# Quantised cross-product residual block followed by layer norm and gated low-rank experts

A Trainium2 kernel in raw Bass, and a series of changes to it. Each change is traced through the code, then its result is given.

The kernel walks T = B * MT row tiles of 128 rows. ACT and DVE quantise x and the context into `q1` and `q2`, PE transposes `q1` into `q1T` through PSUM and multiplies, and row and column sums, added to `xs` separately from the product, correct it for the zero points. Each tile is then normalised, transposed, split into high and low parts and multiplied by the transposed base and gate weights, and a softmax with a learned threshold weights the low-rank experts. Each engine has its own instruction block, and only counting semaphores order them: `flipped` counts PE transposes and sums in the order of the list `flips`, while `q2_ready`, `prod_ready`, `x1_part` and `out_part` count chunks, products and finished pieces of `xs`. The eight PSUM banks are shared by hand, with `flip_bank` waiting for the reader of the last flip placed in a bank before PE flips into it again.

## The inputs

The reference program's inputs, by name, type and shape:

~~~text
x: float32 [2, 512, 1024]
ctx_4096: float32 [2, 1024, 1024]
g_xattn: float32 [1]
g_ffn: float32 [1]
L0_xattn_x1_scale: float32 [1]
L0_xattn_x1_zp: float32 [1]
L0_xattn_x2_scale: float32 [1]
L0_xattn_x2_zp: float32 [1]
L0_ffn_W_base: float32 [1024, 1024]
L0_ffn_b_base: float32 [1024]
L0_ffn_W_gate: float32 [8, 1024]
L0_ffn_W_thr: float32 [1024]
L0_ffn_b_thr: float32 [1]
L0_ffn_A_w: float32 [8, 16, 1024]
L0_ffn_B_w: float32 [8, 1024, 16]
~~~

## The kernel

This version passes the check below. Parts that the changes do not touch are left out, as marked.

~~~python
from contextlib import ExitStack
import concourse.bass as bass
from concourse import mybir
F32 = mybir.dt.float32
F32R = mybir.dt.float32r
BF16 = mybir.dt.bfloat16
FP16 = mybir.dt.float16
U8 = mybir.dt.uint8
ALU = mybir.AluOpType
ACT = mybir.ActivationFunctionType
AX = mybir.AxisListType
P = 128
CENTRE = 128.0
EPS = 1e-5
SCALING = 2.0
MAX_THRESHOLD = 0.125
def gated_block(nc, x, ctx_in, g_x, g_f, x1_scale, x1_zp, x2_scale, x2_zp,
                W_base, b_base, W_gate, W_thr, b_thr, A_w, B_w, out):
    B, S, D = x.shape
    O = W_base.shape[0]
    E, R, _ = A_w.shape
    assert E * R == P and O == D
    KT = D // P
    MT = S // P
    T = B * MT
    H = 512
    NH = D // H
    KH = KT // NH
    CPH = KT // 2
    CPB = NH * CPH
    G = P + E + 1
    GP = G + G % 2
    WC = GP + O
    NP = 3
# ... lines 35 to 37 left out
    NS = 6
    NW = 2
    NU = 3
    A1_AFTER = 3
    WH = O // P // NH
    OWN_W = 4
# ... lines 44 to 51 left out
    for t in range(T):
# ... lines 53 to 55 left out
            flips += late[3:12]
        if t + 1 < T:
            flips += [("ln", t + 1, 0), ("ln", t + 1, 1)]
        flips += [("hw", t, 0)]
        if t == 0:
            flips += late[12:]
        if t + 2 == A1_AFTER:
            flips += [("q1", MT), ("q1", MT + 1)]
        if t + 1 == A1_AFTER:
            flips += [("q1", MT + 2), ("q1", MT + 3)]
    flip_no = {key: n for n, key in enumerate(flips)}
    flip_bank_of, before_in_bank, last_in_bank = {}, {}, {}
    n_alternate = 0
    for n, key in enumerate(flips):
        if key in early:
            i = (5, 0, 7, 6, 5, 0, 6)[early.index(key)]
        elif key in late:
            i = (5, 3, 7, 4, 5, 3, 4, 5, 3, 4, 5, 3, 4, 5)[late.index(key)]
        elif key[0] == "q1" and key[1] >= MT:
            i = (1, 2, 5, 4)[key[1] - MT]
        else:
            i = 6 + n_alternate % 2
            n_alternate += 1
        flip_bank_of[key] = i
        before_in_bank[key] = last_in_bank.get(i)
        last_in_bank[i] = key
# ... lines 82 to 92 left out
    with es:
        def sb(name, shape, dt=F32):
            return es.enter_context(nc.sbuf_tensor(name, shape, dt))
        def sem(name):
            return es.enter_context(nc.semaphore(name))
# ... lines 98 to 124 left out
        with nc.sbuf_tensor("landing", [P, KT * WC + 2 * O + 4 * D], F32) as landing:
# ... lines 126 to 137 left out
        def home(key):
            return own_home[key] if key in own_home else ring[:, slot_of[key], :]
        bank = [es.enter_context(nc.psum_tensor(f"bank{i}", [P, H], F32)) for i in range(8)]
# ... lines 141 to 167 left out
        q1_ready = sem("q1_ready")
        ctx_affine = sem("ctx_affine")
        q2_ready = sem("q2_ready")
        flipped = sem("flipped")
        flip_hi = sem("flip_hi")
        col_added = sem("col_added")
        flip_read = sem("flip_read")
        q1T_copied = sem("q1T_copied")
        prod_ready = sem("prod_ready")
        x1_part = sem("x1_part")
        cols_scaled = sem("cols_scaled")
        cols_added = sem("cols_added")
        row_added = sem("row_added")
        ln_ready = sem("ln_ready")
        g_ready = sem("g_ready")
# ... lines 183 to 192 left out
        def source(key):
            kind, n = key
            dst = home(key)
            if kind == "ctx":
                b, h, k2 = n // CPB, n % CPB // CPH, n % CPH
                src = ctx_in[b, 2 * k2 * P:2 * (k2 + 1) * P, h * H:(h + 1) * H].rearrange("(k p) n -> p k n", p=P)
                return dst.rearrange("p (k n) -> p k n", k=2), src
            if kind == "A":
                return dst, A_w.rearrange("e r d -> (e r) d")
            if kind == "W":
                return dst, W_base[n * P:(n + 1) * P, :]
            if kind == "B":
                return (dst.rearrange("p (e c) -> p e c", e=E),
                        B_w.rearrange("e (p j) r -> p e (j r)", p=P))
        @block.sync
        def _(sp):
            def load_x(t):
                b, m = t // MT, t % MT
                sp.dma_start(xs[:, t, :], x[b, m * P:(m + 1) * P, :]).then_inc(x_loaded[t], 16)
            def load_own(key):
                dst, src = source(key)
                sp.dma_start(dst, src).then_inc(own_loaded[key], 16)
            def load(n):
                key = chunks[n]
                if n >= NS:
                    old = chunks[n - NS]
                    if old[0] == "ctx":
                        sp.wait_ge(ctx_affine, old[1] + 1)
                    elif old[0] == "B":
                        sp.wait_ge(b_regrouped, 1)
                    else:
                        last = (old[0], old[1], 0 if old[0] == "gates" else 1)
                        sp.wait_ge(flipped, flip_no[last] + 1)
                s = slot_of[key]
                if key[0] == "gates":
                    sp.dma_start(ring[0:E, s, :], W_gate).then_inc(slot_loaded[s], 16)
                    sp.dma_start(ring[E:E + 1, s, :], W_thr.rearrange("(a d) -> a d", a=1)).then_inc(gates_loaded, 16)
                else:
                    dst, src = source(key)
                    sp.dma_start(dst, src).then_inc(slot_loaded[s], 16)
            for t in range(MT):
                load_x(t)
            for c in range(CPB):
                load_own(("ctx", c))
            for n in range(NS):
                load(n)
            for o in range(OWN_W, O // P):
# ... lines 240 to 242 left out
            load(NS)
            sp.dma_start(tb[:, :], b_base.rearrange("(a d) -> a d", a=1).to_broadcast([P, O])).then_inc(s_bias, 16)
            load_x(MT + 2)
            load_x(MT + 3)
            for n in range(NS + 1, len(chunks)):
                load(n)
            for t in range(T):
                b, m = t // MT, t % MT
                if t < T - 1:
                    sp.wait_ge(out_part, NP * (t + 1))
                    sp.dma_start(out[b, m * P:(m + 1) * P, :], xs[:, t, :]).then_inc(s_stored, 16)
                else:
                    for i, (_, c, n) in enumerate(outp):
                        sp.wait_ge(out_part, NP * t + i + 1)
                        sp.dma_start(out[b, m * P:(m + 1) * P, c:c + n], xs[:, t, c:c + n]).then_inc(s_stored, 16)
            sp.wait_ge(s_stored, 16 * (T - 1 + NP))
        def arrived(eng, key):
            if key in own_home:
                eng.wait_ge(own_loaded[key], 16)
                return
            eng.wait_ge(slot_loaded[slot_of[key]], 16 * turn_of[key])
# ... lines 264 to 281 left out
        def prod_bank(h, m):
            return ((3, 4, 5, 0), (1, 2, 3, 4))[h][m]
        @block.gpsimd
        def _(pool):
            n_step = [0]
            def link(ins):
                n_step[0] += 1
                ins.then_inc(pool_step, 1)
                pool.wait_ge(pool_step, n_step[0])
            nc.gpsimd.memset(ones_row[:, :], 1.0).then_inc(ones_ready, 1)
            link(nc.gpsimd.memset(idf[:, :], 0.0))
            link(nc.gpsimd.affine_select(out=idf[:, :], in_=idf[:, :], compare_op=ALU.not_equal, fill=1.0,
                                         base=0, pattern=[[-1, P]], channel_multiplier=1))
            nc.gpsimd.tensor_copy(idb[:, :], idf[:, :]).then_inc(s_ident, 1)
            nc.gpsimd.memset(ones_b[:, :], 1.0).then_inc(s_ident, 1)
            nc.gpsimd.memset(ones_h[:, :], 1.0).then_inc(s_ident, 1)
            link(nc.gpsimd.memset(mhalf[:, :], -0.5))
            if GP > G:
                nc.gpsimd.memset(WTh[:, :, G:GP].bitcast(F32), 0.0).then_inc(s_ident, 1)
                nc.gpsimd.memset(WTl[:, :, G:GP].bitcast(F32), 0.0).then_inc(s_ident, 1)
            def ln_coefs(i, t):
                pool.wait_ge(moments[i], 2 * (t + 1))
                ve, y, c, scale, bias = [cf[:, i, t, n:n + 1] for n in range(5)]
                if i == 0:
                    link(nc.gpsimd.tensor_tensor(y, ve, mhalf[:, :], ALU.pow))
                    if t == 0:
                        pool.wait_ge(s_recip, 1)
                    link(nc.gpsimd.tensor_tensor(scale, y, R1, ALU.mult))
                    nc.gpsimd.tensor_scalar(bias, c, scale, Z1, ALU.mult, ALU.add).then_inc(coefs[i], 1)
                else:
                    link(nc.gpsimd.tensor_tensor(scale, ve, mhalf[:, :], ALU.pow))
                    nc.gpsimd.tensor_tensor(bias, c, scale, ALU.mult).then_inc(coefs[i], 1)
            n_add = [0]
            def sum_k(c):
                b, h, k2 = c // CPB, c % CPB // CPH, c % CPH
                pool.wait_ge(q2_ready, c + 1)
                tiles = [q2[:, 2 * k2 + i, h * H:(h + 1) * H] for i in range(2)]
                if k2 == 0:
                    nc.gpsimd.tensor_tensor(colacc[:, h, :], tiles[0], tiles[1], ALU.add).then_inc(col_added, 1)
                    n_add[0] += 1
                else:
                    for tile in tiles:
                        pool.wait_ge(col_added, n_add[0])
                        nc.gpsimd.tensor_tensor(colacc[:, h, :], colacc[:, h, :], tile, ALU.add).then_inc(col_added, 1)
                        n_add[0] += 1
            def add_columns(batch):
                pool.wait_ge(q1_affine, (batch + 1) * MT)
                for b, h, m in [c for c in col_adds if c[0] == batch]:
                    pool.wait_ge(cols_scaled, col_sums.index(("cols", b, h)) + 1)
                    if h == 0:
                        pool.wait_ge(x1_part, b * NH * MT + m + 1)
                    part = xs[:, b * MT + m, h * H:(h + 1) * H]
                    nc.gpsimd.tensor_tensor(part, part, colbc[:, h * H:(h + 1) * H], ALU.add).then_inc(cols_added, 1)
                    if (b, h, m) in ((0, 0, 2), (1, 1, 3)):
                        ln_coefs(1, b * MT)
            def add_bias(t):
                pool.wait_ge(row_added, t + 1)
                nc.gpsimd.tensor_tensor(xs[:, t, :], xs[:, t, :], tb[:, :], ALU.add).then_inc(xb_ready, 1)
            for m in range(MT):
                ln_coefs(0, m)
# ... lines 342 to 345 left out
            ln_coefs(0, MT + 1)
            pool.wait_ge(bias_scaled, 1)
            for t in range(T):
                if t == A1_AFTER:
# ... lines 350 to 364 left out
        def _(act):
# ... lines 366 to 369 left out
            def affine_q1(t):
                if t >= 2:
                    act.wait_ge(q1_ready, t - 1)
                act.wait_ge(coefs[0], t + 1)
                nc.scalar.activation(q1u[:, t % 2, :], xs[:, t, :], ACT.Identity, bias=cf[:, 0, t, 4:5],
                                     scale=cf[:, 0, t, 3:4]).then_inc(q1_affine, 1)
            def affine_ctx(c):
                arrived(act, ("ctx", c))
                s = home(("ctx", c))
                if c >= NU:
                    act.wait_ge(q2_ready, c - NU + 1)
                nc.scalar.activation(q2u[:, c % NU, :], s, ACT.Identity, bias=Z2, scale=R2).then_inc(ctx_affine, 1)
            def add_row_term(t):
                if t % MT == 0:
                    act.wait_ge(flip_read, read_no["rows", t // MT] + 1)
                act.wait_ge(ln_ready, t + 1)
                nc.scalar.activation(xs[:, t, :], xs[:, t, :], ACT.Identity, bias=rt[:, t:t + 1],
                                     scale=1.0).then_inc(row_added, 1)
            def scale_columns(b, h):
                act.wait_ge(flipped, flip_no["cols", b, h] + 1)
                act.wait_ge(s_const, 1)
                nc.scalar.activation(colbc[:, h * H:(h + 1) * H], bank[flip_bank_of["cols", b, h]][:, :],
                                     ACT.Identity, scale=D1C).then_inc(cols_scaled, 1)
            def split_hi(key):
                act.wait_ge(flipped, flip_no[key] + 1)
                if key[0] == "ln" and key[1] >= 2:
                    act.wait_ge(base_part, NP * (key[1] - 1))
                if key[0] == "hw" and key[1]:
                    act.wait_ge(base_part, NP * key[1])
                src, hi, _ = split_views(key)
                nc.scalar.copy(hi, src).then_inc(flip_hi, 1)
            def normalise(t):
                if t >= NW:
                    act.wait_ge(flipped, flip_no["ln", t - NW, 1] + 1)
                w = work[:, t % NW, :]
                act.wait_ge(coefs[1], t + 1)
                nc.scalar.activation(w, xs[:, t, :], ACT.Identity, bias=cf[:, 1, t, 4:5],
                                     scale=cf[:, 1, t, 3:4]).then_inc(ln_ready, 1)
            def gate_exps(t):
                j = t % 2
                g = bank[3 * j]
                act.wait_ge(g_ready, t + 1)
                act.wait_ge(max_ready, t + 1)
                nc.scalar.activation(gt[:, j, 2:3], g[:, G - 1:G], ACT.Exp, bias=NBT, scale=-1.0).then_inc(exp_ready, 1)
                nc.scalar.activation(gt[:, j, 8:8 + E], g[:, P:P + E], ACT.Exp, bias=gt[:, j, 1:2],
                                     accum_out=gt[:, j, 4:5]).then_inc(exp_ready, 1)
            act.wait_ge(scales_spread, 1)
            nc.scalar.copy(prm[:, 0:4], bank[1][:, 256:260]).then_inc(scales_copied, 1)
            affine_q1(0)
            affine_q1(1)
            act.wait_ge(s_recip, 2)
            affine_ctx(0)
            affine_q1(2)
            affine_ctx(1)
            affine_q1(3)
            affine_ctx(2)
            act.wait_ge(params_spread, 1)
            nc.scalar.copy(prm[:, 4:7], bank[2][:, 0:3]).then_inc(s_prm, 1)
            act.wait_ge(s_prm, 1)
            nc.scalar.activation(TGX, GX, ACT.Tanh).then_inc(s_tanh, 1)
            nc.scalar.activation(TGF, GF, ACT.Tanh).then_inc(s_tanh, 1)
            for c in range(3, CPB):
                affine_ctx(c)
            scale_columns(0, 0)
# ... lines 434 to 440 left out
            for key in late[7:10]:
                split_hi(key)
            act.wait_ge(s_bias, 16)
            nc.scalar.activation(tb[:, :], tb[:, :], ACT.Identity, scale=TGF).then_inc(bias_scaled, 1)
            for t in range(T):
                if t + 1 == MT:
                    normalise(MT)
                if t == 0:
                    arrived(act, ("B", 0))
                    act.wait_ge(cols_added, NH * MT - len(own_col_adds))
                    act.wait_ge(x1_part, NH * MT)
                    nc.scalar.activation(colbc[:, :].rearrange("p (j e r) -> p e j r", j=8, e=E),
                                         ring[:, slot_of["B", 0], :].rearrange("p (e j r) -> p e j r", e=E, j=8),
# ... lines 454 to 456 left out
                if t == 0:
                    for key in late[10:12]:
                        split_hi(key)
                if t + 1 < T:
                    split_hi(("ln", t + 1, 0))
                    split_hi(("ln", t + 1, 1))
                split_hi(("hw", t, 0))
                if t == 0:
                    for key in late[12:]:
                        split_hi(key)
                if t + 2 < T and t + 2 != MT:
                    normalise(t + 2)
                if t + 3 == A1_AFTER:
# ... lines 470 to 486 left out
        def _(dve):
            n_step = [0]
            def link(ins):
                n_step[0] += 1
                ins.then_inc(dve_step, 1)
                dve.wait_ge(dve_step, n_step[0])
            def step(ins):
                n_step[0] += 1
                ins.then_inc(dve_step, 1)
            def copy_q1T(t):
                m = t % MT
                dve.wait_ge(flipped, flip_no["q1", t] + 1)
                if t == MT:
                    dve.wait_ge(prod_ready, NH * MT)
                nc.vector.tensor_copy(q1T[:, :, m * P:(m + 1) * P],
                                      bank[flip_bank_of["q1", t]][:, :].bitcast(BF16).rearrange("p (k c) -> p k c", k=KT)
                                      ).then_inc(q1T_copied, 1)
            def half_stats(i, t, h):
                b, m = t // MT, t % MT
                if i == 0:
                    dve.wait_ge(x_loaded[t], 16)
                else:
                    dve.wait_ge(x1_part, (b * NH + h) * MT + m + 1)
                    if (b, h, m) not in own_col_adds:
                        dve.wait_ge(cols_added, col_adds.index((b, h, m)) + 1)
                nc.vector.bn_stats(st[:, t, h, :], xs[:, t, h * H:(h + 1) * H]).then_inc(dve_step, 1)
                n_step[0] += 1
            def ln_moments(i, t, halves=range(NH)):
                for h in halves:
                    half_stats(i, t, h)
                ln_inputs(i, t)
            def ln_inputs(i, t):
                dve.wait_ge(dve_step, n_step[0])
                mean, var = mv[:, i, t, 0:1], mv[:, i, t, 1:2]
                link(nc.vector.bn_aggr(mv[:, i, t, :], st[:, t, :, :].rearrange("p a b -> p (a b)")))
                nc.vector.tensor_scalar(cf[:, i, t, 0:1], var, EPS, None, ALU.add).then_inc(moments[i], 1)
                nc.vector.tensor_scalar(cf[:, i, t, 2:3], mean, -1.0, None, ALU.mult).then_inc(moments[i], 1)
            def round_q1(t):
                dve.wait_ge(q1_affine, t + 1)
                if t >= 2:
                    dve.wait_ge(flipped, flip_no["q1", t - 2] + 1)
                nc.vector.tensor_scalar(q1[:, t % 2, :], q1u[:, t % 2, :], -CENTRE, None, ALU.add).then_inc(q1_ready, 1)
            def round_ctx(c):
                b, h, k2 = c // CPB, c % CPB // CPH, c % CPH
                dve.wait_ge(ctx_affine, c + 1)
                q = q2[:, 2 * k2:2 * k2 + 2, h * H:(h + 1) * H]
                if b:
                    dve.wait_ge(prod_ready, NH * MT)
                nc.vector.tensor_scalar(q, q2u[:, c % NU, :].rearrange("p (k n) -> p k n", k=2),
                                        -CENTRE, None, ALU.add).then_inc(q2_ready, 1)
            def row_term(b):
                dve.wait_ge(flipped, flip_no["rows", b] + 1)
                nc.vector.tensor_scalar(rt[:, b * MT:(b + 1) * MT], bank[flip_bank_of["rows", b]][:, 0:MT], RROW, BROW,
                                        ALU.mult, ALU.add).then_inc(flip_read, 1)
            def add_product(b, h, m):
                n = (b * NH + h) * MT + m
                dve.wait_ge(prod_ready, n + 1)
                if h and (b, h, m) not in own_col_adds:
                    dve.wait_ge(cols_added, col_adds.index((b, h, m)) + 1)
                part = xs[:, b * MT + m, h * H:(h + 1) * H]
                nc.vector.scalar_tensor_tensor(out=part, in0=bank[prod_bank(h, m)][:, :], scalar=CA, in1=part,
                                               op0=ALU.mult, op1=ALU.add).then_inc(x1_part, 1)
            def add_column(b, h, m):
                dve.wait_ge(cols_scaled, col_sums.index(("cols", b, h)) + 1)
                if h == 0:
                    dve.wait_ge(x1_part, b * NH * MT + m + 1)
                part = xs[:, b * MT + m, h * H:(h + 1) * H]
                link(nc.vector.tensor_tensor(part, part, colbc[:, h * H:(h + 1) * H], ALU.add))
            def split_lo(key):
                dve.wait_ge(flip_hi, split_no[key] + 1)
                src, hi, lo = split_views(key)
                nc.vector.tensor_tensor(lo, src, hi.bitcast(F32), ALU.subtract).then_inc(flip_read, 1)
            def gate_max(t):
                j = t % 2
                dve.wait_ge(g_ready, t + 1)
                nc.vector.tensor_reduce(gt[:, j, 1:2], bank[3 * j][:, P:P + E], AX.X, ALU.max,
                                        negate=True).then_inc(max_ready, 1)
            def gate_weights(t):
                j = t % 2
                g = gt[:, j, :]
                dve.wait_ge(exp_ready, 2 * t + 1)
                link(nc.vector.tensor_scalar(g[:, 3:4], g[:, 2:3], 1.0, 1.0 / MAX_THRESHOLD, ALU.add, ALU.mult))
                dve.wait_ge(exp_ready, 2 * (t + 1))
                link(nc.vector.reciprocal(g[:, 5:7], g[:, 3:5]))
                link(nc.vector.scalar_tensor_tensor(out=g[:, 16:16 + E], in0=g[:, 8:8 + E], scalar=g[:, 6:7],
                                                    in1=g[:, 5:6].to_broadcast([P, E]),
                                                    op0=ALU.mult, op1=ALU.subtract))
                link(nc.vector.tensor_scalar(g[:, 24:24 + E], g[:, 16:16 + E], 0.0, 0.0, ALU.max, ALU.add,
                                             accum_out=g[:, 32:33]))
                link(nc.vector.tensor_scalar(g[:, 33:34], g[:, 32:33], 0.0, g[:, 32:33], ALU.is_equal, ALU.add))
                link(nc.vector.reciprocal(g[:, 34:35], g[:, 33:34]))
                if t:
                    dve.wait_ge(flipped, flip_no["hw", t - 1, 0] + 1)
                nc.vector.scalar_tensor_tensor(out=hw[:, :].rearrange("p (e r) -> p e r", e=E),
                                               in0=bank[3 * j][:, 0:P].rearrange("p (e r) -> p e r", e=E),
                                               scalar=g[:, 34:35],
                                               in1=g[:, 24:24 + E].unsqueeze(2).to_broadcast([P, E, R]),
                                               op0=ALU.mult, op1=ALU.mult).then_inc(hw_ready, 1)
            def finish(t):
                j = t % 2
                dve.wait_ge(xb_ready, t + 1)
                for i, (a, c, n) in enumerate(outp):
                    dve.wait_ge(base_part, NP * t + i + 1)
                    part = xs[:, t, c:c + n]
                    nc.vector.scalar_tensor_tensor(out=part, in0=bank[3 * j + i][:, a:a + n], scalar=TGF, in1=part,
                                                   op0=ALU.mult, op1=ALU.add).then_inc(out_part, 1)
            ln_moments(0, 0)
            ln_moments(0, 1)
            dve.wait_ge(scales_copied, 1)
            nc.vector.reciprocal(R1, S1).then_inc(s_recip, 1)
            nc.vector.reciprocal(R2, S2).then_inc(s_recip, 1)
# ... lines 598 to 604 left out
            round_q1(2)
            round_ctx(1)
            copy_q1T(2)
            round_q1(3)
            round_ctx(2)
            copy_q1T(3)
            link(nc.vector.tensor_scalar(D1, Z1, -1.0, CENTRE, ALU.mult, ALU.add))
            link(nc.vector.tensor_scalar(D2, Z2, -1.0, CENTRE, ALU.mult, ALU.add))
            link(nc.vector.tensor_tensor(SS, S1, S2, ALU.mult))
            dve.wait_ge(s_tanh, 2)
            link(nc.vector.tensor_tensor(CA, SS, TGX, ALU.mult))
            nc.vector.tensor_tensor(D1C, CA, D1, ALU.mult).then_inc(s_const, 1)
            dve.wait_ge(s_const, 1)
            link(nc.vector.tensor_tensor(RROW, CA, D2, ALU.mult))
            link(nc.vector.tensor_tensor(Z1D, RROW, D1, ALU.mult))
            link(nc.vector.tensor_scalar(BROW, Z1D, float(D), None, ALU.mult))
            round_ctx(3)
            row_term(0)
            for c in range(4, CPB):
                round_ctx(c)
            link(nc.vector.tensor_scalar(NBT, BT_, -1.0, None, ALU.mult))
            for m in range(MT):
                add_product(0, 0, m)
            add_column(0, 0, 0)
            half_stats(1, 0, 0)
            add_column(0, 1, 0)
            add_product(0, 1, 0)
# ... lines 632 to 643 left out
            for key in late[:3]:
                split_lo(key)
            ln_moments(1, 1)
            for key in late[3:10]:
                split_lo(key)
            for t in range(T):
                if t + 1 == A1_AFTER:
                    copy_q1T(MT)
                    copy_q1T(MT + 1)
                gate_max(t)
                gate_weights(t)
                if t == 0:
                    for key in late[10:12]:
                        split_lo(key)
                if t + 1 < T:
# ... lines 659 to 679 left out
                    round_ctx(CPB + 2)
                if t + 1 == A1_AFTER:
                    round_q1(MT + 3)
                    round_ctx(CPB + 3)
                    round_ctx(CPB + 4)
                    round_ctx(CPB + 5)
                    copy_q1T(MT + 2)
                    copy_q1T(MT + 3)
                finish(t)
                if t + 2 == A1_AFTER:
                    round_q1(MT + 2)
                if t + 1 == A1_AFTER:
                    round_ctx(CPB + 6)
                    row_term(1)
# ... lines 694 to 704 left out
        def _(pe):
            mm = nc.tensor.matmul
            def flip_bank(key):
                old = before_in_bank[key]
                if old and old in copy_no:
                    pe.wait_ge(q1T_copied, copy_no[old] + 1)
                elif old in col_sums:
                    pe.wait_ge(cols_scaled, col_sums.index(old) + 1)
                elif old:
                    pe.wait_ge(flip_read, read_no[old] + 1)
                return bank[flip_bank_of[key]]
            def flip_q1(t):
                pe.wait_ge(q1_ready, t + 1)
                pb = flip_bank(("q1", t))[:, :].bitcast(BF16)
                for k in range(KT):
                    ins = nc.tensor.transpose(pb[:, k * P:(k + 1) * P], q1[:, t % 2, k * P:(k + 1) * P], idb[:, :])
                ins.then_inc(flipped, 1)
            def row_sums(b):
                pe.wait_ge(q1T_copied, (b + 1) * MT)
                pb = flip_bank(("rows", b))
                for m in range(MT):
                    for k in range(KT):
                        ins = mm(pb[:, m:m + 1], q1T[:, k, m * P:(m + 1) * P], ones_b[:, 0:1],
                                 start=(k == 0), stop=(k == KT - 1))
                ins.then_inc(flipped, 1)
            def product_step(h, m, k):
                return mm(bank[prod_bank(h, m)][:, :], q1T[:, k, m * P:(m + 1) * P],
                          q2[:, k, h * H:(h + 1) * H], start=(k == 0), stop=(k == KT - 1))
            def product_chunk(k2, tiles):
                pe.wait_ge(q2_ready, k2 + 1)
                for m in tiles:
                    pe.wait_ge(q1T_copied, m + 1)
                    for k in (2 * k2, 2 * k2 + 1):
                        ins = product_step(0, m, k)
                    if k == KT - 1:
                        ins.then_inc(prod_ready, 1)
            def first_half(after_chunk):
                b = 1
                for k2 in range(CPH):
                    pe.wait_ge(q2_ready, b * NH * CPH + k2 + 1)
                    for m in range(MT):
                        if k2 == 0:
                            pe.wait_ge(q1T_copied, b * MT + (1 if m == 0 else MT))
                        if k2 == 0 and m == 3:
                            pe.wait_ge(out_part, NP * (A1_AFTER - 1) + 1)
                        for k in (2 * k2, 2 * k2 + 1):
                            ins = product_step(0, m, k)
                        if k == KT - 1:
                            ins.then_inc(prod_ready, 1)
                    if k2 in after_chunk:
                        after_chunk[k2]()
            def second_half(b, after_tile):
                for k2 in range(CPH):
                    pe.wait_ge(q2_ready, (b * NH + 1) * CPH + k2 + 1)
                    if b == 0:
                        column_step(1, k2)
                    for m in range(2):
                        for k in (2 * k2, 2 * k2 + 1):
                            ins = product_step(1, m, k)
                        if k == KT - 1:
                            ins.then_inc(prod_ready, 1)
                    if k2 == 2 and 0 in after_tile:
                        after_tile[0]()
                for m in range(1, MT):
                    if m >= 2:
                        pe.wait_ge(x1_part, b * NH * MT + m - 1)
                        for k in range(KT):
                            ins = product_step(1, m, k)
                        ins.then_inc(prod_ready, 1)
                    if m in after_tile:
                        after_tile[m]()
            def column_step(h, k2):
                pb = flip_bank(("cols", 0, h)) if k2 == 0 else bank[flip_bank_of["cols", 0, h]]
                pe.wait_ge(q2_ready, h * CPH + k2 + 1)
                for k in (2 * k2, 2 * k2 + 1):
                    ins = mm(pb[:, :], ones_b[:, :], q2[:, k, h * H:(h + 1) * H], start=(k == 0), stop=(k == KT - 1))
                if k2 == CPH - 1:
                    ins.then_inc(flipped, 1)
            def column_sums(h):
                pb = flip_bank(("cols", 1, h))
                pe.wait_ge(col_added, (h + 1) * (KT - 1))
                mm(pb[:, :], ones_h[:, :], colacc[:, h, :], start=True, stop=True).then_inc(flipped, 1)
            def flip_weight(key):
                if key[0] == "gates":
                    flip_gates()
                elif key[0] == "B":
                    flip_B(key[2])
                else:
                    flip_weights(*key)
            def flip_weights(kind, n, i):
                pb = flip_bank((kind, n, i))
                s = home((kind, n))
                if i == 0:
                    arrived(pe, (kind, n))
                for k in range(KH):
                    ins = nc.tensor.transpose(pb[:, k * P:(k + 1) * P], s[:, (i * KH + k) * P:(i * KH + k + 1) * P],
                                              idf[:, :])
                ins.then_inc(flipped, 1)
            def flip_gates():
                arrived(pe, ("gates", 0))
                pe.wait_ge(gates_loaded, 16)
                pb = flip_bank(("gates", 0, 0))
                for k in range(KT):
                    ins = nc.tensor.transpose(pb[:, k * 16:k * 16 + E + 1],
                                              ring[0:E + 1, slot_of["gates", 0], k * P:(k + 1) * P],
                                              idf[0:E + 1, 0:E + 1])
                ins.then_inc(flipped, 1)
            def flip_B(i):
                pb = flip_bank(("B", 0, i))
                pe.wait_ge(b_regrouped, 1)
                for j in range(4):
                    ins = nc.tensor.transpose(pb[:, j * P:(j + 1) * P], colbc[:, (4 * i + j) * P:(4 * i + j + 1) * P],
                                              idf[:, :])
                ins.then_inc(flipped, 1)
            def flip_ln(t):
                pe.wait_ge(ln_ready, t + 1)
                s = work[:, t % NW, :]
                for i in range(NH):
                    pb = flip_bank(("ln", t, i))
                    for k in range(KH):
                        ins = nc.tensor.transpose(pb[:, k * P:(k + 1) * P],
                                                  s[:, (i * KH + k) * P:(i * KH + k + 1) * P], idf[:, :])
                    ins.then_inc(flipped, 1)
            def combined(t, i, weights=(), middle=None):
                j = t % 2
                a, b = piece[i]
                o = bank[3 * j + i][:, 0:b - a]
                weights = list(weights)
                for k in range(KT):
                    hi, lo = lnTh[:, j, k * P:(k + 1) * P], lnTl[:, j, k * P:(k + 1) * P]
                    mm(o, hi, WTh[:, k, a:b], start=(k == 0), stop=False, skip_group_check=True)
                    mm(o, hi, WTl[:, k, a:b], start=False, stop=False, skip_group_check=True)
                    ins = mm(o, lo, WTh[:, k, a:b], start=False, stop=(k == KT - 1), skip_group_check=True)
                    if weights and k == 1:
                        pe.wait_ge(x1_part, NH * MT)
                    if weights and k:
                        flip_weight(weights.pop(0))
                    if middle and k == KT // 2:
                        middle()
                if i == 0:
                    ins.then_inc(g_ready, 1)
            def flip_hw(t):
                pe.wait_ge(hw_ready, t + 1)
                pb = flip_bank(("hw", t, 0))
                nc.tensor.transpose(pb[:, 0:P], hw[:, :], idf[:, :]).then_inc(flipped, 1)
            def moe(t, pieces):
                j = t % 2
                pe.wait_ge(flip_read, read_no[late[-1] if t == 0 else ("hw", t, 0)] + 1)
                hi, lo = hwTh[:, :], hwTl[:, :]
                for i in pieces:
                    a, c, n = outp[i]
                    o = bank[3 * j + i][:, a:a + n]
                    mm(o, hi, BTh[:, c:c + n], start=False, stop=False, skip_group_check=True)
                    mm(o, hi, BTl[:, c:c + n], start=False, stop=False, skip_group_check=True)
                    mm(o, lo, BTh[:, c:c + n], start=False, stop=True, skip_group_check=True).then_inc(base_part, 1)
            def keep_busy(n):
                for _ in range(n):
                    mm(bank[1][:, 0:P], idb[:, :], idb[:, :], start=True, stop=True)
            def flip_early(a, b):
                pe.wait_ge(x1_part, MT)
                for key in early[a:b]:
                    flip_weight(key)
            pe.wait_ge(ones_ready, 1)
            pe.wait_ge(s_scales, 4 * 16)
            mm(bank[1][:, 256:260], ones_row[:, :], prow[:, 0:4], start=True, stop=True).then_inc(scales_spread, 1)
            pe.wait_ge(s_param, 3 * 16)
            mm(bank[2][:, 0:3], ones_row[:, :], prow[:, 4:7], start=True, stop=True).then_inc(params_spread, 1)
            pe.wait_ge(s_ident, 3 + 2 * (GP > G))
            pe.wait_ge(coefs[0], 1)
# ... lines 874 to 879 left out
            flip_q1(2)
            product_chunk(1, (0, 1))
            flip_q1(3)
            product_chunk(0, (2, 3))
            row_sums(0)
            product_chunk(1, (2, 3))
            for k2 in range(CPH):
                column_step(0, k2)
                if k2 >= 2:
                    product_chunk(k2, range(MT))
            second_half(0, {1: lambda: flip_early(0, 4),
                            2: lambda: flip_early(4, 7)})
            flip_ln(0)
            flip_weight(late[0])
            pe.wait_ge(x1_part, NH * MT - 1)
            flip_weight(late[1])
            flip_weight(late[2])
            pe.wait_ge(flip_read, read_no[early[5]] + 1)
            for t in range(T):
                if t == A1_AFTER:
                    first_half({0: lambda: (row_sums(1), column_sums(0))})
                    pe.wait_ge(out_part, NP * t)
                    column_sums(1)
                    second_half(1, {})
                    pe.wait_ge(x1_part, 2 * NH * MT - 1)
                if t >= 2:
                    pe.wait_ge(out_part, NP * (t - 1))
                if t == 1:
                    pe.wait_ge(flip_read, read_no[late[-1]] + 1)
# ... lines 909 to 913 left out
                if t + 1 < T:
                    flip_ln(t + 1)
                if t == 0:
                    pe.wait_ge(flip_read, read_no[late[5]] + 1)
                if t == A1_AFTER:
                    pe.wait_ge(x1_part, 2 * NH * MT)
                if t + 1 == A1_AFTER:
                    pe.wait_ge(q1T_copied, MT + 2)
                combined(t, 1)
                flip_hw(t)
                if t == 0:
                    pe.wait_ge(flip_read, read_no[late[11]] + 1)
                if t == 0:
                    combined(t, 2, late[12:])
                else:
                    combined(t, 2, middle=lambda: moe(t, (0, 1)))
                if t + 2 == A1_AFTER or t + 1 == A1_AFTER:
                    pe.wait_ge(out_part, NP * t)
                    first = 2 * MT - 2 * (A1_AFTER - t)
                    flip_q1(first)
                    flip_q1(first + 1)
                moe(t, (0, 1, 2) if t == 0 else (2,))
_INS = ['x', 'ctx_4096', 'g_xattn', 'g_ffn', 'L0_xattn_x1_scale', 'L0_xattn_x1_zp', 'L0_xattn_x2_scale',
        'L0_xattn_x2_zp', 'L0_ffn_W_base', 'L0_ffn_b_base', 'L0_ffn_W_gate', 'L0_ffn_W_thr', 'L0_ffn_b_thr',
        'L0_ffn_A_w', 'L0_ffn_B_w']
def kernel(**inputs):
    import numpy as _np
# ... lines 941 to 945 left out
    for name in _INS:
        a = _np.ascontiguousarray(inputs[name])
        arrays[f"in_{name}_dram"] = a
        args.append(nc.dram_tensor(f"in_{name}_dram", a.shape, _mybir.dt.from_np(a.dtype), kind="ExternalInput").ap())
    shape = inputs['x'].shape
    args.append(nc.dram_tensor("out_0_dram", shape, _mybir.dt.float32, kind="ExternalOutput").ap())
# ... lines 952 to 955 left out
~~~

## The check

Each version is built for the chip and then run in the instruction-level simulator with its race detector on. The run must end, and the outputs must be finite and agree with the reference within bounds. A version can fail by a data race (a PSUM bank conflict among them), a semaphore race, a deadlock, NaN or inf, wrong values, a read of memory that it has not written, or a refusal by the build. The simulator fills memory that was never written with NaN and refuses most reads of bytes that still belong to an earlier tile.

## Change 1, to the kernel above

~~~diff
--- before.py
+++ after.py
@@ -171,6 +171,7 @@
         flipped = sem("flipped")
         flip_hi = sem("flip_hi")
         col_added = sem("col_added")
+        chunk_added = sem("chunk_added")
         flip_read = sem("flip_read")
         q1T_copied = sem("q1T_copied")
         prod_ready = sem("prod_ready")
@@ -534,6 +535,16 @@
                     dve.wait_ge(prod_ready, NH * MT)
                 nc.vector.tensor_scalar(q, q2u[:, c % NU, :].rearrange("p (k n) -> p k n", k=2),
                                         -CENTRE, None, ALU.add).then_inc(q2_ready, 1)
+            def add_chunk(c):
+                h, k2 = c // CPH, c % CPH
+                chunk = [q2[:, 2 * k:2 * k + 2, h * H:(h + 1) * H] for k in range(CPH)]
+                if k2 == 1 and h:
+                    dve.wait_ge(flipped, flip_no["cols", 0, 0] + 1)
+                dve.wait_ge(q2_ready, c + 1)
+                if k2 > 1:
+                    dve.wait_ge(chunk_added, h * (CPH - 1) + k2 - 1)
+                nc.vector.tensor_tensor(colacc[:, :, :], chunk[0] if k2 == 1 else colacc[:, :, :], chunk[k2],
+                                        ALU.add).then_inc(chunk_added, 1)
             def row_term(b):
                 dve.wait_ge(flipped, flip_no["rows", b] + 1)
                 nc.vector.tensor_scalar(rt[:, b * MT:(b + 1) * MT], bank[flip_bank_of["rows", b]][:, 0:MT], RROW, BROW,
@@ -608,6 +619,8 @@
             round_q1(3)
             round_ctx(2)
             copy_q1T(3)
+            add_chunk(1)
+            add_chunk(2)
             link(nc.vector.tensor_scalar(D1, Z1, -1.0, CENTRE, ALU.mult, ALU.add))
             link(nc.vector.tensor_scalar(D2, Z2, -1.0, CENTRE, ALU.mult, ALU.add))
             link(nc.vector.tensor_tensor(SS, S1, S2, ALU.mult))
@@ -619,9 +632,12 @@
             link(nc.vector.tensor_tensor(Z1D, RROW, D1, ALU.mult))
             link(nc.vector.tensor_scalar(BROW, Z1D, float(D), None, ALU.mult))
             round_ctx(3)
+            add_chunk(3)
             row_term(0)
             for c in range(4, CPB):
                 round_ctx(c)
+                if c > CPH:
+                    add_chunk(c)
             link(nc.vector.tensor_scalar(NBT, BT_, -1.0, None, ALU.mult))
             for m in range(MT):
                 add_product(0, 0, m)
@@ -756,8 +772,6 @@
             def second_half(b, after_tile):
                 for k2 in range(CPH):
                     pe.wait_ge(q2_ready, (b * NH + 1) * CPH + k2 + 1)
-                    if b == 0:
-                        column_step(1, k2)
                     for m in range(2):
                         for k in (2 * k2, 2 * k2 + 1):
                             ins = product_step(1, m, k)
@@ -765,6 +779,8 @@
                             ins.then_inc(prod_ready, 1)
                     if k2 == 2 and 0 in after_tile:
                         after_tile[0]()
+                if b == 0:
+                    column_wide(1)
                 for m in range(1, MT):
                     if m >= 2:
                         pe.wait_ge(x1_part, b * NH * MT + m - 1)
@@ -773,13 +789,12 @@
                         ins.then_inc(prod_ready, 1)
                     if m in after_tile:
                         after_tile[m]()
-            def column_step(h, k2):
-                pb = flip_bank(("cols", 0, h)) if k2 == 0 else bank[flip_bank_of["cols", 0, h]]
-                pe.wait_ge(q2_ready, h * CPH + k2 + 1)
-                for k in (2 * k2, 2 * k2 + 1):
-                    ins = mm(pb[:, :], ones_b[:, :], q2[:, k, h * H:(h + 1) * H], start=(k == 0), stop=(k == KT - 1))
-                if k2 == CPH - 1:
-                    ins.then_inc(flipped, 1)
+            def column_wide(h):
+                pb = flip_bank(("cols", 0, h))
+                pe.wait_ge(chunk_added, (h + 1) * (CPH - 1))
+                for i in range(2):
+                    ins = mm(pb[:, :], ones_h[:, :], colacc[:, i, :], start=(i == 0), stop=(i == 1))
+                ins.then_inc(flipped, 1)
             def column_sums(h):
                 pb = flip_bank(("cols", 1, h))
                 pe.wait_ge(col_added, (h + 1) * (KT - 1))
@@ -883,10 +898,9 @@
             product_chunk(0, (2, 3))
             row_sums(0)
             product_chunk(1, (2, 3))
-            for k2 in range(CPH):
-                column_step(0, k2)
-                if k2 >= 2:
-                    product_chunk(k2, range(MT))
+            for k2 in range(2, CPH):
+                product_chunk(k2, range(MT))
+            column_wide(0)
             second_half(0, {1: lambda: flip_early(0, 4),
                             2: lambda: flip_early(4, 7)})
             flip_ln(0)
~~~

Batch 0's column sums now come from chunk sums that add_chunk builds in colacc on the vector engine, which column_wide reduces with two matmuls each half. Two things are to be checked: whether colacc keeps each half's sums until column_wide has read them, against later writes by add_chunk and sum_k, and whether the chunk_added and flipped waits between add_chunk and column_wide can all be met.

KT is 8, so CPH is 4 and CPB is 8. `add_chunk(1)` starts `colacc` from `chunk[0]` and `chunk[1]`, calls 2 and 3 add the rest, and `column_wide(0)` reads at `chunk_added` 3. The next write, `add_chunk(5)`, waits for `flip_no["cols", 0, 0] + 1`, raised by the second matmul of `column_wide(0)`. The Trainium skill's TensorE page has matmuls complete in program order, so both reads are over. A batch 1 `sum_k` waits for `q2_ready` 9 or more, thus for `round_ctx(8)`, which waits for `prod_ready` 8. The last two of those come from tiles m = 2 and 3, issued on PE after `column_wide(1)`.

Six `add_chunk` calls give six increments. Their own waits are 1, 2, 4 and 5, each met by earlier DVE calls; `column_wide` waits for 3 and 6. Before `column_wide(0)`, PE needs `q1T_copied` 4, `q2_ready` 4 and `chunk_added` 3, all from DVE work ahead of `add_chunk(5)`. `column_wide(1)` follows `column_wide(0)` and precedes the early flips, so `flipped` counts in the same order as with `column_step`.

Verdict: it passes the check.

Result: the version passed the check.

## Change 2, on top of change 1

~~~diff
--- before.py
+++ after.py
@@ -317,6 +317,8 @@
                 b, h, k2 = c // CPB, c % CPB // CPH, c % CPH
                 pool.wait_ge(q2_ready, c + 1)
                 tiles = [q2[:, 2 * k2 + i, h * H:(h + 1) * H] for i in range(2)]
+                if c == CPB:
+                    pool.wait_ge(flipped, flip_no["cols", 0, 1] + 1)
                 if k2 == 0:
                     nc.gpsimd.tensor_tensor(colacc[:, h, :], tiles[0], tiles[1], ALU.add).then_inc(col_added, 1)
                     n_add[0] += 1
@@ -636,8 +638,6 @@
             row_term(0)
             for c in range(4, CPB):
                 round_ctx(c)
-                if c > CPH:
-                    add_chunk(c)
             link(nc.vector.tensor_scalar(NBT, BT_, -1.0, None, ALU.mult))
             for m in range(MT):
                 add_product(0, 0, m)
~~~

The vector engine's loop over the second half's chunks no longer calls add_chunk, and sum_k waits on flipped for ("cols", 0, 1) before its first batch 1 write to colacc. Two things are to be checked: whether chunk_added reaches the count that column_wide(1) waits for, and whether colacc holds the second half's chunk sums when column_wide(1) reads it.

CPH is 4. Every `chunk_added` increment comes from `add_chunk`, and the calls left are `add_chunk(1)`, `add_chunk(2)` and `add_chunk(3)`, so the count ends at 3. `column_wide(0)` waits for 1 * 3 = 3 and passes. `column_wide(1)`, called from `second_half(0, ...)`, waits for `(h + 1) * (CPH - 1)` = 6. No instruction on any engine can add the missing 3.

PE stops there, so `flipped` never gets the count for ("cols", 0, 1). `scale_columns(0, 1)` needs that count, and `add_column(0, 1, 0)` on DVE needs the `cols_scaled` count that follows it, so ACT and DVE stop too. Tiles m = 2 and 3 lie behind `column_wide(1)` on PE, so `prod_ready` stays at 6, `round_ctx(8)` cannot pass its wait for 8, and no batch 1 `sum_k` can run.

For the second place, the call with k2 == 1 restarts `colacc` from `chunk[0]`, and for h = 1 that was `add_chunk(5)`. `colacc` still holds the first half's sums, a second fault that would give wrong columns. The wait stands ahead of that read, so the kernel hangs first.

Verdict: it deadlocks.

Result: the version deadlocked.

~~~text
DeadlockException: Deadlock detected!
simulate(): machine quiescent with 11 timeline(s) still parked — deadlock:
  Core 0: PE is stuck at I-1401 (Matmult, kernel.py:796): chunk_added (Sem153) is 3 and must be >= 6. Everything found on this core that adds to it has run; DVE I-679 (TensorTensor, kernel.py:548) is the last in program order.
  Core 0: DVE is stuck at I-707 (TensorTensor, kernel.py:567): cols_scaled (Sem158) is 1 and must be >= 2. ACT I-358 (Activation, kernel.py:394) would add 1, but comes 1 instruction after I-357, where ACT is stuck; 2 more instructions would add to it.
  Core 0: ACT is stuck at I-357 (EventSemaphore, just before kernel.py:394): flipped (Sem150) is 6 and must be >= 7. PE I-1402 (Matmult, kernel.py:796) would add 1, but comes 1 instruction after I-1401, where PE is stuck; 52 more instructions would add to it.
[cut]
~~~

## Change 3, on top of change 1

~~~diff
--- before.py
+++ after.py
@@ -317,6 +317,8 @@
                 b, h, k2 = c // CPB, c % CPB // CPH, c % CPH
                 pool.wait_ge(q2_ready, c + 1)
                 tiles = [q2[:, 2 * k2 + i, h * H:(h + 1) * H] for i in range(2)]
+                if c == CPB:
+                    pool.wait_ge(flipped, flip_no["cols", 0, 1] + 1)
                 if k2 == 0:
                     nc.gpsimd.tensor_tensor(colacc[:, h, :], tiles[0], tiles[1], ALU.add).then_inc(col_added, 1)
                     n_add[0] += 1
@@ -619,8 +621,6 @@
             round_q1(3)
             round_ctx(2)
             copy_q1T(3)
-            add_chunk(1)
-            add_chunk(2)
             link(nc.vector.tensor_scalar(D1, Z1, -1.0, CENTRE, ALU.mult, ALU.add))
             link(nc.vector.tensor_scalar(D2, Z2, -1.0, CENTRE, ALU.mult, ALU.add))
             link(nc.vector.tensor_tensor(SS, S1, S2, ALU.mult))
~~~

The calls add_chunk(1) and add_chunk(2) are removed, and sum_k waits on flipped for ("cols", 0, 1) before its first batch 1 write to colacc. Two things are to be checked: whether chunk_added reaches the counts that add_chunk(3) and column_wide(0) wait for, and whether colacc holds the sum of all the first half's chunks when column_wide(0) reads it.

CPH is 4. On DVE the first `add_chunk` left is `add_chunk(3)`, after `round_ctx(3)`, with h = 0 and k2 = 3. Since k2 > 1 it waits for `chunk_added` to reach `h * (CPH - 1) + k2 - 1` = 2. Only `add_chunk` raises `chunk_added`, and the remaining calls, for c = 5, 6 and 7, come later in the same DVE program. The count is 0 and stays 0.

DVE therefore stops before `row_term(0)` and `round_ctx(4)`. PE runs its first-half products, whose `q2_ready` waits end at 4, and then needs `chunk_added` 3 in `column_wide(0)`, which only DVE could supply. ACT stops at `affine_ctx(7)`, which needs `q2_ready` 5, a count owed by `round_ctx(4)`. DVE waits on its own later calls and the other two wait on DVE, and the new wait in `sum_k` is never reached.

As for `colacc`, the call with k2 == 1 starts the sum from `chunk[0]` and `chunk[1]`. With it gone, `add_chunk(3)` would add `chunk[3]` to an unwritten `colacc`, a second fault. Its semaphore wait precedes that read, so the deadlock is met first.

Verdict: it deadlocks.

Result: the version deadlocked.

~~~text
DeadlockException: Deadlock detected!
simulate(): machine quiescent with 45 timeline(s) still parked — deadlock:
  core 0 I-1381: parked on DeviceAcquire { device: Engine { engine: PE, component: WAIT_STAGE }, role: OTHER, parts: DeviceParts { mask: 65535, mode: 0 } }
  core 0 I-1381: parked on SemWait { wait: SyncWait { sync_type: semaphore, id: 153, ant_name: Some("chunk_added"), wait_mode: sem_ge_imm, wait_value: Some(3), wait_reg: None }, receive_overhead_ns: 29 }
  core 0 I-1382: parked on DeviceAcquire { device: Engine { engine: PE, component: WAIT_STAGE }, role: OTHER, parts: DeviceParts { mask: 65535, mode: 0 } }
  core 0 I-1384: parked on DeviceAcquire { device: Engine { engine: PE, component: WAIT_STAGE }, role: OTHER, parts: DeviceParts { mask: 65535, mode: 0 } }
[cut]
~~~

## Change 4, on top of change 1

~~~diff
--- before.py
+++ after.py
@@ -317,6 +317,8 @@
                 b, h, k2 = c // CPB, c % CPB // CPH, c % CPH
                 pool.wait_ge(q2_ready, c + 1)
                 tiles = [q2[:, 2 * k2 + i, h * H:(h + 1) * H] for i in range(2)]
+                if c == CPB:
+                    pool.wait_ge(flipped, flip_no["cols", 0, 1] + 1)
                 if k2 == 0:
                     nc.gpsimd.tensor_tensor(colacc[:, h, :], tiles[0], tiles[1], ALU.add).then_inc(col_added, 1)
                     n_add[0] += 1
~~~

Before the first batch 1 write to colacc, sum_k on the gpsimd engine also waits on flipped for ("cols", 0, 1). Two things are to be checked: whether flipped can reach that count without work that the gpsimd engine issues only after this wait, and whether column_wide(1) has finished reading colacc for batch 0 before sum_k overwrites it.

The new wait follows `pool.wait_ge(q2_ready, c + 1)`, which for c = CPB = 8 asks for 9 counts. The ninth comes from `round_ctx(8)`, which waits for `prod_ready` 8. Four of those are first-half products and two are tiles m = 0 and 1 of `second_half(0, ...)`. The last two are tiles m = 2 and 3, which PE issues after `column_wide(1)`. Matmuls complete in program order by the Trainium skill's TensorE page, so once `q2_ready` reaches 9, `column_wide(1)` has raised `flipped` for ("cols", 0, 1). The added wait is already met when gpsimd arrives at it, and needs nothing gpsimd issues later.

`column_wide(1)` reads `colacc[:, 0, :]` and `colacc[:, 1, :]` with two matmuls and puts `then_inc(flipped, 1)` on the second. That count means both reads are done. `chunk_added` 6, which they waited for, puts `add_chunk(7)` before them. `sum_k(8)` writes `colacc[:, 0, :]` behind the count, and later chunks follow on the gpsimd queue, so batch 0's sums are consumed before any of them is overwritten.

Verdict: it passes the check.

Result: the version passed the check.
